# A change to a kernel

A Trainium2 kernel in raw Bass. Each change is traced through the code before it is run; then its result is given, and at the end why.

## The inputs

From the reference program:

~~~python
kernel_name = 'mk_flamingo_gated_d1_seqx_r4_4ac406'
~~~

The reference program's inputs, by name, type and shape:

~~~text
x: float32 [128, 128, 256]
ctx_1024: float32 [128, 128, 256]
fside_Bx16xSxS2_0: float32 [128, 16, 128, 128]
g_xattn: float32 [1]
g_ffn: float32 [1]
L0_xattn_Wq: float32 [256, 256]
L0_xattn_bq: float32 [256]
L0_xattn_Aq: float32 [8, 256]
L0_xattn_Bq: float32 [256, 8]
L0_xattn_Wk: float32 [256, 256]
L0_xattn_bk: float32 [256]
L0_xattn_Ak: float32 [8, 256]
L0_xattn_Bk: float32 [256, 8]
L0_xattn_Wv: float32 [256, 256]
L0_xattn_bv: float32 [256]
L0_xattn_Av: float32 [8, 256]
L0_xattn_Bv: float32 [256, 8]
L0_ffn_Wg: float32 [256, 8]
L0_ffn_bg: float32 [8]
L0_ffn_W1: float32 [8, 256, 256]
L0_ffn_b1: float32 [8, 256]
L0_ffn_W2: float32 [8, 256, 256]
L0_ffn_b2: float32 [8, 256]
~~~

## The kernel

This version passes the check below. Parts that the changes do not touch are left out, as marked.

~~~python
from contextlib import ExitStack
import concourse.bass as bass
from concourse import mybir
F32 = mybir.dt.float32
I32 = mybir.dt.int32
BF16 = mybir.dt.bfloat16
ALU = mybir.AluOpType
ACT = mybir.ActivationFunctionType
AX = mybir.AxisListType
P = 128
N = 128
HID = 256
KC = HID // P
HEADS = 16
# ... lines 15 to 19 left out
TOKENS = N * P
U = 8
FT = 256
HALVES = FT // P
# ... lines 24 to 26 left out
LIST = EXPERTS * TOKENS + TILES * FT
PAIRS = [(0, 0), (0, 1), (0, 2), (1, 0), (1, 1), (2, 0)]
ROWS = D * len(PAIRS)
CELL = 32
# ... lines 31 to 35 left out
class At:
    def __init__(self, i, k, width):
        self.i, self.k, self.width = i, k, width
    def slot(self, m):
        return self.k % m
    def n(self, mul=1, add=0):
        v = self.k * mul + add
        return self.i * (self.width * mul) + v
    def per(self, m, mul=1, add=0):
        v = (self.k // m) * mul + add
        return self.i * (self.width // m * mul) + v
    def minus(self, lag):
        return At(self.i, self.k - lag, self.width)
    def reached(self, least):
        return not isinstance(self.i, int) or self.i * self.width + self.k >= least
# ... lines 51 to 59 left out
def flamingo_block(nc, x, ctx_in, bias, g_xattn, g_ffn, wqT, bq, aq, bqT, wkT, bk, ak, bkT, wvT, bv, av, bvT,
                   wg, bg, w1, w2, b2, consts, row_consts, ids_const, out):
    ctx = ExitStack()
    with ctx:
        def sb(name, shape, dt=F32):
            return ctx.enter_context(nc.sbuf_tensor(name, shape, dt))
        def sem(name):
            return ctx.enter_context(nc.semaphore(name))
        x2_dram = nc.dram_tensor("x2_dram", (TOKENS, HID), F32, kind="Internal").ap()
        list_dram = nc.dram_tensor("list_dram", (LIST, 1), I32, kind="Internal").ap()
# ... lines 70 to 76 stand in the diff
        iota = cst[:, C_IOTA:C_IOTA + 32].rearrange("p (j e) -> p j e", e=EXPERTS)
        ebase = cst[:, C_BASE:C_BASE + 32].rearrange("p (j e) -> p j e", e=EXPERTS)
        W = {w: sb(f"w{w}", [P, KC, HID]) for w in "qkv"}
        A = {w: sb(f"a{w}", [RANK, HID]) for w in "qkv"}
        B = {w: sb(f"b{w}", [RANK, HID]) for w in "qkv"}
        bq_col = sb("bq_col", [P, KC])
        bk_col = sb("bk_col", [P, KC])
        bv_row = sb("bv_row", [1, HID])
# ... lines 85 to 88 left out
        x_sb = sb("x_sb", [P, 8, HID])
        ctx_sb = sb("ctx_sb", [P, 4, HID])
        sc = sb("sc", [P, 4, HEADS * P])
        xn = sb("xn", [P, 2, HID])
        XT = sb("XT", [P, 2, 2 * KC, 2 * P])
        F = {w: sb(f"f{w}", [P, KC * 2 * P]) for w in "qk"}
        REST = {w: sb(f"rest{w}", [P, KC * 2 * P]) for w in "qk"}
        PART = {w: sb(f"part{w}", [P, 3, KC * 2 * P], BF16) for w in "qk"}
        ST = {w: sb(f"st{w}", [ROWS, 2, HEADS, 2 * P], BF16) for w in "qk"}
        V = sb("V", [P, 8, HEADS, CELL])
        PT = sb("PT", [P, 2, HEADS * P])
        OT = sb("OT", [P, HEADS // 4 * P])
        negmax = sb("negmax", [P, 2, HEADS])
        rden = sb("rden", [P, HEADS])
        x2 = sb("x2", [P, 2, HID])
        xn2 = sb("xn2", [P, 2, HID])
        x2T = sb("x2T", [P, 2, KC, P])
        st, mv = sb("st", [P, 2, 6]), sb("mv", [P, 2, 2])
        ve, rs = sb("ve", [P, 2, 1]), sb("rs", [P, 2, 1])
        L = sb("L", [P, 4, EXPERTS])
        lmax, key, pick = sb("lmax", [P, 4]), sb("key", [P, 4, EXPERTS]), sb("pick", [P, 4])
        OH = sb("OH", [P, 4, EXPERTS])
# ... lines 111 to 117 stand in the diff
        zero8 = sb("zero8", [1, EXPERTS])
        end = sb("end", [1, EXPERTS])
        past = sb("past", [1, TILES, EXPERTS])
        ptn = sb("ptn", [1, TILES, EXPERTS])
        e_f, s_f, b_f, ec_f = (sb(t, [1, TILES]) for t in ("e_f", "s_f", "b_f", "ec_f"))
        tile_e = sb("tile_e", [1, TILES], I32)
        tile_b = sb("tile_b", [1, TILES], I32)
        ids = sb("ids", [P, 8, HALVES], I32)
        idc = sb("idc", [P, 4, HALVES], I32)
        old_sc = sc[:].rearrange("p s c -> p (s c)")
        xg = old_sc[:, 0:8 * FT * KC].rearrange("p (s a h) -> p s a h", s=8, a=HALVES)
        w2_sb = old_sc[:, 8 * FT * KC:12 * FT * KC].rearrange("p (s w) -> p s w", s=4)
        xgn = sb("xgn", [P, 2, HALVES, HID])
        xgT = sb("xgT", [P, 2, KC, FT])
        hT = sb("hT", [P, 2, KC, FT])
        w1_sb = sb("w1_sb", [P, 4, KC * HID + KC])
        b2_sb = sb("b2_sb", [1, 4, HID])
        stg, mvg = sb("stg", [P, HALVES, 6]), sb("mvg", [P, HALVES, 2])
        veg, rsg = sb("veg", [P, HALVES]), sb("rsg", [P, HALVES])
        og = sb("og", [P, 2, HALVES, HID])
        bank = [ctx.enter_context(nc.psum_tensor(f"bank{i}", [P, 512], F32)) for i in range(8)]
        b_s, b_t = bank[0:2], bank[2:4]
        b_o, b_x, b_vk, b_q = bank[4], bank[5], bank[6], bank[7]
# ... lines 141 to 143 left out
        s_set = sem("s_set")
        s_list0 = sem("s_list0")
        s_setp, s_setd, s_seta, s_setg = sem("s_setp"), sem("s_setd"), sem("s_seta"), sem("s_setg")
        x_in = [sem(f"x_in{i}") for i in range(8)]
        ctx_inn = [sem(f"ctx_in{i}") for i in range(4)]
        bias_in = [sem(f"bias_in{i}") for i in range(4)]
        st_ok, mv_ok = [sem(f"st_ok{i}") for i in range(2)], [sem(f"mv_ok{i}") for i in range(2)]
        ve_ok, rs_ok, xn_ok, xn2_ok = (sem(t) for t in ("ve_ok", "rs_ok", "xn_ok", "xn2_ok"))
        xt_ready, xt_evac = sem("xt_ready"), sem("xt_evac")
        v_ready, v_evac = sem("v_ready"), sem("v_evac")
        q_ready, q_evac, k_ready, k_evac = sem("q_ready"), sem("q_evac"), sem("k_ready"), sem("k_evac")
        p0_ok, p1_ok, rest_ok, p2_ok = sem("p0_ok"), sem("p1_ok"), sem("rest_ok"), sem("p2_ok")
        qk_in = [sem(f"qk_in{i}") for i in range(2)]
        s_ready, s_used, max_ok, sub_ok = sem("s_ready"), sem("s_used"), sem("max_ok"), sem("sub_ok")
        tr_ready, pt_ready = sem("tr_ready"), sem("pt_ready")
        o_ready, o_used = sem("o_ready"), sem("o_used")
        ot_ready, ot_evac = sem("ot_ready"), sem("ot_evac")
        rden_ok, x2_ok = sem("rden_ok"), sem("x2_ok")
        x2_out = [sem(f"x2_out{i}") for i in range(2)]
        x2t_ready, x2t_evac = sem("x2t_ready"), sem("x2t_evac")
        l_ok, lmax_ok, lt_ok, key_ok, pick_ok, oh_ok, cnt0_ok, cnt_ok = (
            sem(t) for t in ("l_ok", "lmax_ok", "lt_ok", "key_ok", "pick_ok", "oh_ok", "cnt0_ok", "cnt_ok"))
        ids4_ok, ids4_next = sem("ids4_ok"), sem("ids4_next")
        pos_ok, where_ok, slotf_ok, slot_ok, ids_out = (
            sem(t) for t in ("pos_ok", "where_ok", "slotf_ok", "slot_ok", "ids_out"))
        c_ready, s_tab, tab_ok = sem("c_ready"), sem("s_tab"), sem("tab_ok")
        ids_in = [sem(f"ids_in{i}") for i in range(8)]
        w1_in = [sem(f"w1_in{i}") for i in range(4)]
        w2_in = [sem(f"w2_in{i}") for i in range(4)]
        idc_ok = sem("idc_ok")
        xg_in = [sem(f"xg_in{i}") for i in range(8)]
        stg_ok, mvg_ok, veg_ok, rsg_ok, xgn_ok = (sem(t) for t in ("stg_ok", "mvg_ok", "veg_ok", "rsg_ok", "xgn_ok"))
        gt_ready, gt_evac, h_ready, h_ok, y_ready, og_ok = (
            sem(t) for t in ("gt_ready", "gt_evac", "h_ready", "h_ok", "y_ready", "og_ok"))
        og_out = [sem(f"og_out{i}") for i in range(2)]
        SETUP_DMAS = 20
        x_seq = x.rearrange("(a n) s h -> n s (a h)", a=1)
        ctx_seq = ctx_in.rearrange("(a n) s h -> n s (a h)", a=1)
# ... lines 182 to 189 stand in the diff
        def seq(i, k, lag):
            t = At(i, k - lag, U)
            if isinstance(i, int) and not 0 <= i * U + k - lag < N:
                return None
            return t
        def tile(i, k, lag):
            t = At(i, k - lag, FU)
            if isinstance(i, int) and not 0 <= i * FU + k - lag < TILES:
                return None
            return t
        def norms_at(i, k):
            which = [n for n, lag in enumerate((-5, 2)) if seq(i, k, lag)]
            return (which[0], which[-1] + 1) if which else None
        @block.sync
        def _(sp):
            def load(dst, src):
                sp.dma_start(dst, src).then_inc(s_set, 16)
            load(cst[:], consts)
            load(row[:], row_consts)
            load(ids4[:], ids_const)
# ... lines 210 to 221 left out
            sp.wait_ge(s_setg, 1)
            sp.dma_start(list_dram.rearrange("(p c) o -> p (c o)", p=P), empty[:]).then_inc(s_list0, 16)
            def step(i, k):
                t = seq(i, k, -6)
                if t:
                    if t.reached(4):
                        sp.wait_ge(xt_ready, t.n(1, -3))
                        sp.nop(nofuse=True)
                    sp.dma_start(ctx_sb[:, t.slot(4), :], ctx_seq[t.n()]).then_inc(ctx_inn[t.slot(4)], 16)
                    if t.reached(8):
                        sp.wait_ge(x2_ok, t.n(1, -7))
                        sp.nop(nofuse=True)
                        sp.wait_ge(xn_ok, t.n(1, -7))
                        sp.nop(nofuse=True)
                    sp.dma_start(x_sb[:, t.slot(8), :], x_seq[t.n()]).then_inc(x_in[t.slot(8)], 16)
                t = seq(i, k, -2)
                if t and t.slot(2) == 0:
                    pair = t.k // 2 % 2
                    sp.wait_ge(p2_ok, t.per(2, 2, 2))
                    sp.nop(nofuse=True)
                    if t.reached(4):
                        sp.wait_ge(s_ready, t.n(4, -8))
                    sp.nop(nofuse=True)
                    for w, which in (("q", 0), ("k", 1)):
                        for r, parts in enumerate(PAIRS):
                            sp.dma_start(ST[w][D * r:D * r + D, pair].rearrange("d (h c) t -> d h (c t)", c=KC),
                                         PART[w][:, parts[which], :]).then_inc(qk_in[pair], 16)
                t = seq(i, k, 2)
                if t:
                    sp.wait_ge(x2_ok, t.n(1, 1))
                    sp.nop(nofuse=True)
                    sp.dma_start(x2_seq[t.n()], x2[:, t.slot(2), :]).then_inc(x2_out[t.slot(2)], 16)
                t = seq(i, k, -3)
                if t:
                    if t.reached(4):
                        sp.wait_ge(tr_ready, t.n(4, -12))
                        sp.nop(nofuse=True)
                    for h in range(0, HEADS, 8):
                        sp.dma_start(sc[:, t.slot(4), h * P:(h + 8) * P].rearrange("p (h k) -> p h k", h=8),
                                     bias_seq[t.n(), :, h:h + 8, :]).then_inc(bias_in[t.slot(4)], 16)
            run_steps(sp, FIRST, LAST, U, LOOP, step)
            for q in x2_out:
                sp.wait_ge(q, 16 * (N // 2))
            sp.wait_ge(ids_out, 16 * N)
            sp.wait_ge(tab_ok, 1)
            def fstep(i, k):
                t = tile(i, k, -5)
                if t:
                    if t.reached(8):
                        sp.wait_ge(og_out[t.slot(2)], t.per(2, 16 * HALVES, -48 * HALVES))
                        sp.nop(nofuse=True)
                    b = sp.value_load(tile_b[0:1, bass.ds(t.n(), 1)], min_val=0, max_val=LIST - FT)
                    sp.dma_start(ids[:, t.slot(8), :],
                                 list_dram[bass.ds(b, FT), :].rearrange("(p a) o -> p (a o)", p=P)
                                 ).then_inc(ids_in[t.slot(8)], 16)
                t = tile(i, k, -2)
                if t:
                    if t.reached(4):
                        sp.wait_ge(y_ready, t.n(1, -3))
                        sp.nop(nofuse=True)
                    e = sp.value_load(tile_e[0:1, bass.ds(t.n(), 1)], min_val=0, max_val=EXPERTS - 1)
                    sp.dma_start(w1_sb[:, t.slot(4)], w1[e]).then_inc(w1_in[t.slot(4)], 16)
                    sp.dma_start(w2_sb[:, t.slot(4)], w2[e]).then_inc(w2_in[t.slot(4)], 16)
                    sp.dma_start(b2_sb[:, t.slot(4)], b2[bass.ds(e, 1), :]).then_inc(w2_in[t.slot(4)], 16)
            run_steps(sp, FFIRST, FLAST, FU, FLOOP, fstep)
            for q in og_out:
                sp.wait_ge(q, 16 * HALVES * TILES // 2)
        @block.gpsimd
        def _(pool):
            nc.gpsimd.memset(empty[:], NO_TOKEN).then_inc(s_setg, 1)
            nc.gpsimd.memset(V[:], 1.0).then_inc(s_setg, 1)
            pool.wait_ge(s_setd, 9)
            pool.wait_ge(s_list0, 16)
            def subtract_max(t, h):
                pool.wait_ge(max_ok, t.n(2, h + 1))
# ... lines 297 to 334 stand in the diff
            def fstep(i, k):
                t = tile(i, k, -3)
                if t:
                    pool.wait_ge(idc_ok, t.n(1, 1))
                    if t.reached(8):
                        pool.wait_ge(og_ok, t.n(1, -7))
                    pool.nop(nofuse=True)
                    for a in range(HALVES):
                        nc.gpsimd.indirect_dma_start(
# ... lines 344 to 354 stand in the diff
                    pool.nop(nofuse=True)
                    for a in range(HALVES):
                        nc.gpsimd.indirect_dma_start(
# ... lines 358 to 363 stand in the diff
            mm = nc.tensor.matmul
            pe.wait_ge(s_set, 16 * SETUP_DMAS)
            for n, w in enumerate("qkv"):
                for c in range(KC):
                    ins = mm(bank[n][:, c * HID:(c + 1) * HID], A[w][:, c * P:(c + 1) * P], B[w][:],
                             start=True, stop=True)
            ins.then_inc(s_setp, 1)
            pe.wait_ge(s_setd, 9)
            def scores(t, q):
                pair, tok = t.k // 2 % 2, P * t.slot(2)
                if q == 0 and t.slot(2) == 0:
                    pe.wait_ge(qk_in[pair], t.per(4, 32 * len(PAIRS), 32 * len(PAIRS)))
                if q >= 2 or t.reached(1):
                    pe.wait_ge(s_used, t.n(4, q - 1))
                for h in range(4 * q, 4 * q + 4):
                    col = h % 8 * KC + h // 8
                    ins = mm(b_s[q % 2][:, P * (h % 4):P * (h % 4) + P], ST["q"][:, pair, col, tok:tok + P],
                             ST["k"][:, pair, col, tok:tok + P], start=True, stop=True)
                ins.then_inc(s_ready, 1)
            def turn(t, q):
                if q % 2 == 0:
                    pe.wait_ge(sub_ok, t.n(2, q // 2 + 1))
                if q >= 2 or t.reached(1):
                    pe.wait_ge(pt_ready, t.n(4, q - 1))
                for h in range(4):
                    o = 512 * q + P * h
# ... lines 390 to 396 stand in the diff
                if prev:
                    turn(prev, 0)
                if fin:
                    pe.wait_ge(pt_ready, fin.n(4, 4))
                    if fin.reached(1):
                        pe.wait_ge(ot_evac, fin.n())
                    pe.wait_ge(xt_evac, nxt.n() if nxt else N)
                    for h in range(HEADS):
                        j = h % 4
                        ins = mm(b_x[CELL * j:CELL * j + CELL, P * (h // 4):P * (h // 4) + P],
# ... lines 407 to 416 stand in the diff
                if fin:
                    pe.wait_ge(ot_evac, fin.n(1, 1))
                    for g in range(HEADS // 4):
                        ins = nc.tensor.transpose(b_o[:, P * g:P * g + P], OT[:, P * g:P * g + P], ident)
                if gate:
                    pe.wait_ge(x2t_evac, gate.n(1, 1))
                    for c in range(KC):
                        ins = mm(log_ps, x2T[:, gate.slot(2), c, :], wg_sb[:, c, :],
                                 start=(c == 0), stop=(c == KC - 1))
                grp = seq(i, k, 5)
                if grp and grp.slot(4) == 3:
                    pe.wait_ge(cnt_ok, grp.per(4, 4, 4))
                    mm(pos_ps, tri, OH[:], start=True, stop=False)
                    ins = mm(pos_ps, ones, CNT[:, 0:4, :], start=False, stop=True)
                if ins:
                    ins.then_inc(o_ready, 1)
                if nxt:
                    pe.wait_ge(xn_ok, nxt.n(1, 1))
                    pe.wait_ge(ctx_inn[nxt.slot(4)], nxt.per(4, 16, 16))
                    if nxt.reached(1):
                        pe.wait_ge(xt_evac, nxt.n())
                    if fin:
                        pe.wait_ge(ot_evac, fin.n(1, 1))
                    for c in range(KC):
                        nc.tensor.transpose(b_x[:, c * P:c * P + P],
                                            xn[:, nxt.slot(2), c * P:c * P + P], ident)
                    for c in range(KC):
                        ins = nc.tensor.transpose(b_x[:, (KC + c) * P:(KC + c) * P + P],
                                                  ctx_sb[:, nxt.slot(4), c * P:c * P + P], ident)
                    ins.then_inc(xt_ready, 1)
                if cur:
# ... lines 448 to 462 stand in the diff
                    if nxt.reached(1):
                        pe.wait_ge(v_evac, nxt.n())
                    if nxt.reached(2):
                        pe.wait_ge(k_evac, nxt.per(2))
                    mm(b_vk[:, 0:HID], ones[0:1, :], bv_row[:], start=True, stop=False)
                    for c in range(KC):
                        ins = mm(b_vk[:, 0:HID], XT[:, pair, KC + c, tok:tok + P], W["v"][:, c, :],
                                 start=False, stop=(c == KC - 1))
                    ins.then_inc(v_ready, 1)
                if cur:
                    scores(cur, 3)
                if prev:
                    turn(prev, 3)
                if nxt and nxt.slot(2) == 1:
                    if nxt.reached(2):
                        pe.wait_ge(q_evac, nxt.per(2))
                    if old:
                        pe.wait_ge(x2t_evac, old.n(1, 1))
                    for o in range(KC):
                        for c in range(KC):
# ... lines 483 to 494 stand in the diff
            def fstep(i, k):
                t = tile(i, k, 0)
                if t:
                    pe.wait_ge(gt_evac, t.n(1, 1))
                    pe.wait_ge(w1_in[t.slot(4)], t.per(4, 16, 16))
                    if t.reached(2):
                        pe.wait_ge(h_ok, t.n(1, -1))
                    for o in range(KC):
                        for c in range(KC):
                            ins = mm(bank[2 + t.slot(2)][:, FT * o:FT * o + FT],
                                     w1_sb[:, t.slot(4), c * HID + o * P:c * HID + o * P + P],
                                     xgT[:, t.slot(2), c, :], start=(c == 0), stop=(c == KC - 1))
                    ins.then_inc(h_ready, 1)
                t = tile(i, k, 1)
                if t:
                    pe.wait_ge(h_ok, t.n(1, 1))
                    pe.wait_ge(w2_in[t.slot(4)], t.per(4, 32, 32))
                    if t.reached(2):
                        pe.wait_ge(og_ok, t.n(1, -1))
                    for a in range(HALVES):
                        y_half = bank[6 + t.slot(2)][:, HID * a:HID * a + HID]
                        mm(y_half, ones[0:1, :], b2_sb[:, t.slot(4), :], start=True, stop=False)
                        for c in range(KC):
                            ins = mm(y_half, hT[:, t.slot(2), c, a * P:a * P + P],
                                     w2_sb[:, t.slot(4), c * HID:c * HID + HID], start=False, stop=(c == KC - 1))
                    ins.then_inc(y_ready, 1)
                t = tile(i, k, -1)
                if t:
                    pe.wait_ge(xgn_ok, t.n(HALVES, HALVES))
                    if t.reached(2):
                        pe.wait_ge(gt_evac, t.n(1, -1))
                    for c in range(KC):
                        for a in range(HALVES):
                            o = c * FT + a * P
                            ins = nc.tensor.transpose(bank[t.slot(2)][:, o:o + P],
                                                      xgn[:, t.slot(2), a, c * P:c * P + P], ident)
                    ins.then_inc(gt_ready, 1)
            run_steps(pe, FFIRST, FLAST, FU, FLOOP, fstep)
        @block.scalar
        def _(act):
            act.wait_ge(s_set, 16 * SETUP_DMAS)
# ... lines 536 to 558 stand in the diff
                    if nxt.reached(4):
# ... lines 560 to 577 stand in the diff
                        act.wait_ge(ot_ready, nxt.n(1, -7))
# ... lines 579 to 600 stand in the diff
                if t:
                    act.wait_ge(h_ready, t.n(1, 1))
                    if t.reached(2):
                        act.wait_ge(y_ready, t.n(1, -1))
                    for o in range(KC):
                        ins = nc.scalar.activation(hT[:, t.slot(2), o, :],
                                                   bank[2 + t.slot(2)][:, FT * o:FT * o + FT], ACT.Gelu,
                                                   bias=w1_sb[:, t.slot(4), KC * HID + o:KC * HID + o + 1])
                    ins.then_inc(h_ok, 1)
                t = tile(i, k, -1)
                if t:
                    act.wait_ge(gt_ready, t.n(1, 1))
                    if t.reached(2):
                        act.wait_ge(h_ready, t.n(1, -1))
                    nc.scalar.copy(xgT[:, t.slot(2)], bank[t.slot(2)][:].rearrange("p (c t) -> p c t", t=FT)
# ... lines 616 to 618 left out
        def _(dve):
# ... lines 620 to 622 left out
            for n, w in enumerate("qkv"):
                nc.vector.scalar_tensor_tensor(out=W[w][:], in0=bank[n][:].rearrange("p (c h) -> p c h", c=KC),
                                               scalar=LORA, in1=W[w][:], op0=ALU.mult, op1=ALU.add).then_inc(s_setd, 1)
# ... lines 626 to 628 left out
            nc.vector.tensor_scalar(W["q"][:], W["q"][:], D ** -0.5, None, ALU.mult).then_inc(s_setd, 1)
            nc.vector.tensor_scalar(bq_col[:], bq_col[:], D ** -0.5, None, ALU.mult).then_inc(s_setd, 1)
            nc.vector.tensor_scalar(W["v"][:], W["v"][:], tg[:, 0:1], None, ALU.mult).then_inc(s_setd, 1)
            nc.vector.tensor_scalar(bv_row[:], bv_row[:], tg[0:1, 0:1], None, ALU.mult).then_inc(s_setd, 1)
            dve.wait_ge(s_setd, 9)
            def row_apply(src, dst, mv, rs, rs_s, done, at, free=None):
                dve.wait_ge(rs_s, at)
                if free:
                    dve.wait_ge(*free)
                nc.vector.tensor_scalar(dst, src, mv[:, 0:1], rs, ALU.subtract, ALU.mult).then_inc(done, 1)
            def add_bias(t, q):
                if q == 0:
                    dve.wait_ge(bias_in[t.slot(4)], t.per(4, 32, 32))
# ... lines 642 to 652 left out
            def step(i, k):
                cur, done, gate, ahead = seq(i, k, 0), seq(i, k, 2), seq(i, k, 4), seq(i, k, -5)
                here = At(i, k, U)
                if cur:
                    add_bias(cur, 0)
                    add_bias(cur, 1)
                    row_max(cur, 0)
                if here.reached(2) and (gate or done or seq(i, k, 5)):
                    dve.wait_ge(o_ready, here.n(1, -1))
                    if gate:
                        if gate.slot(4) == 0 and gate.reached(4):
                            dve.wait_ge(oh_ok, gate.per(4))
                        ins = nc.vector.tensor_tensor(L[:, gate.slot(4), :], log_ps, bg_all[:], ALU.add)
                        ins.then_inc(l_ok, 1)
                    grp = seq(i, k, 5)
                    if grp and grp.slot(4) == 3:
                        g = grp.per(4, 1, 1)
                        if grp.reached(7):
                            dve.wait_ge(ids4_next, grp.per(4))
                        ins = nc.vector.tensor_tensor(where[:], pos_ps, ebase, ALU.add)
                        ins.then_inc(pos_ok, 1)
                        dve.wait_ge(pos_ok, g)
                        nc.vector.tensor_tensor(where[:], where[:], OH[:], ALU.mult).then_inc(where_ok, 1)
# ... lines 676 to 685 stand in the diff
                        nc.vector.reciprocal(rden[:], o_ps[:, :, D]).then_inc(rden_ok, 1)
                        dve.wait_ge(rden_ok, done.n(1, 1))
                        if done.reached(2):
                            dve.wait_ge(x2_out[done.slot(2)], done.per(2, 16))
                        y = x2[:, done.slot(2), :]
                        nc.vector.tensor_tensor(y.rearrange("p (h d) -> p h d", d=D), o_ps[:, :, 0:D],
                                                rden[:].unsqueeze(2).broadcast_to([P, HEADS, D]),
                                                ALU.mult).then_inc(o_used, 1)
                        dve.wait_ge(o_used, here.n(1, -1))
                        nc.vector.tensor_tensor(y, y, x_sb[:, done.slot(8), :], ALU.add).then_inc(x2_ok, 1)
                    else:
                        if gate:
                            dve.wait_ge(l_ok, gate.n(1, 1))
                        dve.sem_inc(o_used, 1)
                norms = []
                if ahead:
                    norms.append((0, ahead, x_sb[:, ahead.slot(8), :]))
                    dve.wait_ge(x_in[ahead.slot(8)], ahead.per(8, 16, 16))
# ... lines 704 to 726 left out
                if gate and gate.slot(4) == 3:
                    g = gate.per(4, 1, 1)
                    dve.wait_ge(l_ok, gate.n(1, 1))
# ... lines 730 to 744 left out
                    for j in range(4):
                        nc.vector.tensor_tensor(CNT[:, j + 1, :], CNT[:, j, :], OH[:, j, :], ALU.add).then_inc(cnt_ok, 1)
                        dve.wait_ge(cnt_ok, gate.per(4, 4, j + 1))
            run_steps(dve, FIRST, LAST, U, LOOP, step)
            made = [0]
            def link(ins):
                made[0] += 1
                ins.then_inc(s_tab, 1)
                dve.wait_ge(s_tab, made[0])
            M = TOKENS // FT
            dve.wait_ge(c_ready, 1)
            link(nc.vector.tensor_copy(cnt[:], b_o[0:1, 0:EXPERTS]))
            link(nc.vector.tensor_tensor(over[:], cnt[:].unsqueeze(2).broadcast_to([1, EXPERTS, M]),
# ... lines 758 to 760 left out
            link(nc.vector.tensor_tensor(past[:], row[:, R_J:R_J256].rearrange("p (j e) -> p j e", e=EXPERTS),
                                         end[:].unsqueeze(1).broadcast_to([1, TILES, EXPERTS]), ALU.is_ge))
            link(nc.vector.tensor_tensor(ptn[:], past[:], nt[:].unsqueeze(1).broadcast_to([1, TILES, EXPERTS]),
# ... lines 764 to 766 left out
            link(nc.vector.scalar_tensor_tensor(out=b_f[:], in0=s_f[:], scalar=float(-FT), in1=row[:, R_J256:R_END],
                                                op0=ALU.mult, op1=ALU.add))
            link(nc.vector.scalar_tensor_tensor(out=b_f[:], in0=e_f[:], scalar=float(TOKENS), in1=b_f[:],
                                                op0=ALU.mult, op1=ALU.add))
            link(nc.vector.tensor_scalar(ec_f[:], e_f[:], float(EXPERTS - 1), None, ALU.min))
# ... lines 772 to 790 stand in the diff
                    if t.reached(2):
                        dve.wait_ge(og_out[t.slot(2)], t.per(2, 16 * HALVES))
                    nc.vector.scalar_tensor_tensor(out=og[:, t.slot(2)].rearrange("p a h -> p (a h)"),
# ... lines 794 to 799 stand in the diff
                    for a in range(HALVES):
                        nc.vector.bn_stats(stg[:, a, :], xg[:, t.slot(8), a, :]).then_inc(stg_ok, 1)
                    for a in range(HALVES):
                        dve.wait_ge(stg_ok, t.n(HALVES, a + 1))
                        dve.nop(nofuse=True)
# ... lines 805 to 810 stand in the diff
    import concourse.bacc as bacc
    from concourse.bass_utils import run_bass_kernel_spmd
    a = {k: np.ascontiguousarray(v) for k, v in inputs.items()}
    def chunks(m):
        return np.ascontiguousarray(m.reshape(KC, P, -1).transpose(1, 0, 2))
    arrays = {
        "x": a["x"], "ctx_in": a["ctx_1024"], "bias": a["fside_Bx16xSxS2_0"],
        "g_xattn": a["g_xattn"].reshape(1), "g_ffn": a["g_ffn"].reshape(1),
    }
    def heads_inside(m):
        return np.ascontiguousarray(m.reshape(-1, KC, 8, D).transpose(0, 1, 3, 2).reshape(-1, HID))
    for w in "qkv":
# ... lines 823 to 825 left out
        b = b.reshape(1, HID) if w == "v" else b
# ... lines 827 to 857 left out
~~~

## The check

Each version is built for the chip and then run in the instruction-level simulator with its race detector on. The run must end, and the outputs must be finite and agree with the reference within bounds. A version can fail by a data race, a semaphore race, a deadlock, NaN or inf, wrong values, a read of memory that it has not written, or a refusal by the build. The simulator fills memory that was never written with NaN and refuses most reads of bytes that still belong to an earlier tile.

## Change 1, to the kernel above

~~~diff
--- before.py
+++ after.py
@@ -70,7 +70,7 @@
         cst = sb("cst", [P, C_END])
         row = sb("row", [1, R_END])
         ids4 = sb("ids4", [P, 4])
-        ids4_i = sb("ids4_i", [P, 4], I32)
+        ids4_i = sb("ids4_i", [P, 2, 4], I32)
         empty = sb("empty", [P, LIST // P], I32)
         ident, tri, ones = cst[:, C_ID:C_ID + P], cst[:, C_TRI:C_TRI + P], cst[:, C_ONE:C_ONE + P]
         minus_half = cst[:, C_HALF:C_HALF + 1]
@@ -111,7 +111,7 @@
         CNT = sb("CNT", [P, 5, EXPERTS])
         where = sb("where", [P, 4, EXPERTS])
         slot_f = sb("slot_f", [P, 4])
-        slot_i = sb("slot_i", [P, 4], I32)
+        slot_i = sb("slot_i", [P, 2, 4], I32)
         cnt = sb("cnt", [1, EXPERTS])
         over = sb("over", [1, EXPERTS, TOKENS // FT])
         nt = sb("nt", [1, EXPERTS])
@@ -182,8 +182,8 @@
         bias_seq = bias.rearrange("n h q k -> n q h k")
         x2_seq = x2_dram.rearrange("(n s) h -> n s h", s=P)
         out_rows = out.rearrange("n s h -> (n s) h")
-        LOOP = (1, N // U - 1)
-        FIRST, LAST = -6, N + 5
+        LOOP = (2, N // U - 1)
+        FIRST, LAST = -6, N + 8
         FLOOP = (1, TILES // FU - 1)
         FFIRST, FLAST = -5, TILES + 1
         block = ctx.enter_context(nc.Block())
@@ -297,38 +297,46 @@
                 s = sc[:, t.slot(4), 1024 * h:1024 * h + 1024].rearrange("p (h k) -> p h k", h=8)
                 m = negmax[:, t.slot(2), 8 * h:8 * h + 8].unsqueeze(2).broadcast_to([P, 8, P])
                 nc.gpsimd.tensor_tensor(s, s, m, ALU.add).then_inc(sub_ok, 1)
+            def rest(t, n):
+                w = "qk"[n]
+                pool.wait_ge(p0_ok, t.per(2, 2, n + 1))
+                if t.reached(2):
+                    pool.wait_ge(p2_ok, t.per(2, 2, n - 1))
+                nc.gpsimd.tensor_tensor(REST[w][:], F[w][:], PART[w][:, 0, :], ALU.subtract).then_inc(rest_ok, 1)
+            def last_part(t, n):
+                w = "qk"[n]
+                pool.wait_ge(p1_ok, t.per(2, 2, n + 1))
+                nc.gpsimd.tensor_tensor(PART[w][:, 2, :], REST[w][:], PART[w][:, 1, :],
+                                        ALU.subtract).then_inc(p2_ok, 1)
             def step(i, k):
                 cur, late = seq(i, k, 0), seq(i, k, -2)
-                if late and late.slot(2) == 0:
-                    for n, w in enumerate("qk"):
-                        pool.wait_ge(p0_ok, late.per(2, 2, n + 1))
-                        if late.reached(2):
-                            pool.wait_ge(p2_ok, late.per(2, 2))
-                        nc.gpsimd.tensor_tensor(REST[w][:], F[w][:], PART[w][:, 0, :],
-                                                ALU.subtract).then_inc(rest_ok, 1)
+                split = late and late.slot(2) == 0
+                if split:
+                    rest(late, 0)
                 if cur:
                     subtract_max(cur, 0)
+                if split:
+                    rest(late, 1)
                 norms = norms_at(i, k)
                 if norms:
                     a, b = norms
                     pool.wait_ge(ve_ok, At(i, k, U).n(1, 6))
                     nc.gpsimd.tensor_tensor(rs[:, a:b, 0], ve[:, a:b, 0], minus_half.broadcast_to([P, b - a]),
                                             ALU.pow).then_inc(rs_ok, 1)
-                if late and late.slot(2) == 0:
-                    for n, w in enumerate("qk"):
-                        pool.wait_ge(p1_ok, late.per(2, 2, n + 1))
-                        nc.gpsimd.tensor_tensor(PART[w][:, 2, :], REST[w][:], PART[w][:, 1, :],
-                                                ALU.subtract).then_inc(p2_ok, 1)
+                if split:
+                    last_part(late, 0)
                 if cur:
                     subtract_max(cur, 1)
-                t = seq(i, k, 6)
-                if t and t.slot(4) == 3:
+                if split:
+                    last_part(late, 1)
+                t = seq(i, k, 9)
+                if t:
                     pool.wait_ge(slot_ok, t.per(4, 1, 1))
                     pool.nop(nofuse=True)
-                    for j in range(4):
-                        nc.gpsimd.indirect_dma_start(
-                            list_dram, bass.IndirectOffsetOnAxis(ap=slot_i[:, j:j + 1], axis=0),
-                            ids4_i[:, j:j + 1], None).then_inc(ids_out, 16)
+                    g, j = t.k // 4 % 2, t.slot(4)
+                    nc.gpsimd.indirect_dma_start(
+                        list_dram, bass.IndirectOffsetOnAxis(ap=slot_i[:, g, j:j + 1], axis=0),
+                        ids4_i[:, g, j:j + 1], None).then_inc(ids_out, 16)
             run_steps(pool, FIRST, LAST, U, LOOP, step)
             for q in x2_out:
                 pool.wait_ge(q, 16 * (N // 2))
@@ -344,11 +352,6 @@
                             xg[:, t.slot(8), a, :], None, x2_dram,
                             bass.IndirectOffsetOnAxis(ap=idc[:, t.slot(4), a:a + 1], axis=0)
                         ).then_inc(xg_in[t.slot(8)], 16)
-                t = tile(i, k, -2)
-                if t:
-                    pool.wait_ge(veg_ok, t.n(1, 1))
-                    nc.gpsimd.tensor_tensor(rsg[:], veg[:], minus_half.broadcast_to([P, HALVES]),
-                                            ALU.pow).then_inc(rsg_ok, 1)
                 t = tile(i, k, 2)
                 if t:
                     pool.wait_ge(og_ok, t.n(1, 1))
@@ -358,6 +361,11 @@
                             out_rows, bass.IndirectOffsetOnAxis(ap=ids[:, t.slot(8), a:a + 1], axis=0),
                             og[:, t.slot(2), a, :], None, bounds_check=TOKENS - 1, oob_is_err=False
                         ).then_inc(og_out[t.slot(2)], 16)
+                t = tile(i, k, -2)
+                if t:
+                    pool.wait_ge(veg_ok, t.n(1, 1))
+                    nc.gpsimd.tensor_tensor(rsg[:], veg[:], minus_half.broadcast_to([P, HALVES]),
+                                            ALU.pow).then_inc(rsg_ok, 1)
             run_steps(pool, FFIRST, FLAST, FU, FLOOP, fstep)
         @block.tensor
         def _(pe):
@@ -390,7 +398,7 @@
                     ins = nc.tensor.transpose(b_t[q % 2][:, P * h:P * h + P], sc[:, t.slot(4), o:o + P], ident)
                 ins.then_inc(tr_ready, 1)
             def step(i, k):
-                nxt, cur, prev, fin, old, gate = (seq(i, k, lag) for lag in (-4, 0, 1, 2, 3, 4))
+                nxt, late, cur, prev, fin, old, gate = (seq(i, k, lag) for lag in (-4, -2, 0, 1, 2, 3, 4))
                 here = At(i, k, U)
                 if cur:
                     scores(cur, 0)
@@ -407,10 +415,27 @@
                                  V[:, fin.slot(8), h, :], PT[:, fin.slot(2), P * h:P * h + P],
                                  start=True, stop=True, tile_position=(0, CELL * j))
                     ins.then_inc(ot_ready, 1)
+                if late and late.slot(2) == 0:
+                    pair = late.k // 2 % 2
+                    pe.wait_ge(v_evac, late.n(1, 2))
+                    for o in range(KC):
+                        for c in range(KC):
+                            ins = mm(b_vk[:, 256 * o:256 * o + 256], W["k"][:, c, o * P:o * P + P],
+                                     XT[:, pair, KC + c, :], start=(c == 0), stop=(c == KC - 1))
+                    ins.then_inc(k_ready, 1)
                 if cur:
                     scores(cur, 1)
                 if prev:
                     turn(prev, 1)
+                if old:
+                    pe.wait_ge(xn2_ok, old.n(1, 1))
+                    if old.reached(1):
+                        pe.wait_ge(x2t_evac, old.n())
+                    pe.wait_ge(q_evac, nxt.per(2) if nxt else N // 2)
+                    for c in range(KC):
+                        ins = nc.tensor.transpose(b_q[:, c * P:c * P + P],
+                                                  xn2[:, old.slot(2), c * P:c * P + P], ident)
+                    ins.then_inc(x2t_ready, 1)
                 ins = None
                 if here.reached(3):
                     pe.wait_ge(o_used, here.n(1, -2))
@@ -448,15 +473,6 @@
                     scores(cur, 2)
                 if prev:
                     turn(prev, 2)
-                if old:
-                    pe.wait_ge(xn2_ok, old.n(1, 1))
-                    if old.reached(1):
-                        pe.wait_ge(x2t_evac, old.n())
-                    pe.wait_ge(q_evac, nxt.per(2) if nxt else N // 2)
-                    for c in range(KC):
-                        ins = nc.tensor.transpose(b_q[:, c * P:c * P + P],
-                                                  xn2[:, old.slot(2), c * P:c * P + P], ident)
-                    ins.then_inc(x2t_ready, 1)
                 if nxt:
                     pair, tok = nxt.k // 2 % 2, P * nxt.slot(2)
                     pe.wait_ge(xt_evac, nxt.n(1, 1))
@@ -483,12 +499,6 @@
                             ins = mm(b_q[:, 256 * o:256 * o + 256], W["q"][:, c, o * P:o * P + P],
                                      XT[:, pair, c, :], start=(c == 0), stop=(c == KC - 1))
                     ins.then_inc(q_ready, 1)
-                    pe.wait_ge(v_evac, nxt.n(1, 1))
-                    for o in range(KC):
-                        for c in range(KC):
-                            ins = mm(b_vk[:, 256 * o:256 * o + 256], W["k"][:, c, o * P:o * P + P],
-                                     XT[:, pair, KC + c, :], start=(c == 0), stop=(c == KC - 1))
-                    ins.then_inc(k_ready, 1)
             run_steps(pe, FIRST, LAST, U, LOOP, step)
             pe.wait_ge(o_used, N + 3)
             mm(b_o[:, 0:EXPERTS], ones, CNT[:, 4, :], start=True, stop=True).then_inc(c_ready, 1)
@@ -536,23 +546,49 @@
             nc.scalar.activation(tg[:], g_raw[:], ACT.Tanh).then_inc(s_seta, 1)
             act.wait_ge(s_setd, 9)
             act.wait_ge(s_setg, 2)
+            def project(t, n):
+                w, ps, ready, evac, col = (("q", b_q, q_ready, q_evac, bq_col),
+                                           ("k", b_vk, k_ready, k_evac, bk_col))[n]
+                act.wait_ge(ready, t.per(2, 1, 1))
+                if t.reached(2):
+                    act.wait_ge(rest_ok, t.per(2, 2, n - 1))
+                    act.wait_ge(qk_in[(t.k // 2 + 1) % 2], t.minus(2).per(4, 32 * len(PAIRS), 32 * len(PAIRS)))
+                for o in range(KC):
+                    ins = nc.scalar.activation(F[w][:, 256 * o:256 * o + 256], ps[:, 256 * o:256 * o + 256],
+                                               ACT.Identity, bias=col[:, o:o + 1])
+                ins.then_inc(evac, 1)
+                act.wait_ge(evac, t.per(2, 1, 1))
+                nc.scalar.copy(PART[w][:, 0, :], F[w][:]).then_inc(p0_ok, 1)
+            def second_part(t, n):
+                w = "qk"[n]
+                act.wait_ge(rest_ok, t.per(2, 2, n + 1))
+                nc.scalar.copy(PART[w][:, 1, :], REST[w][:]).then_inc(p1_ok, 1)
+            def probs(t, q):
+                act.wait_ge(tr_ready, t.n(4, q + 1))
+                if q == 0 and t.reached(2):
+                    act.wait_ge(ot_ready, t.n(1, -1))
+                nc.scalar.activation(PT[:, t.slot(2), 512 * q:512 * q + 512], b_t[q % 2][:],
+                                     ACT.Exp).then_inc(pt_ready, 1)
             def step(i, k):
                 nxt, late, prev, fin, old = (seq(i, k, lag) for lag in (-4, -2, 1, 2, 3))
-                def probs(q):
-                    act.wait_ge(tr_ready, prev.n(4, q + 1))
-                    if q == 0 and prev.reached(2):
-                        act.wait_ge(ot_ready, prev.n(1, -1))
-                    nc.scalar.activation(PT[:, prev.slot(2), 512 * q:512 * q + 512], b_t[q % 2][:],
-                                         ACT.Exp).then_inc(pt_ready, 1)
+                split = late and late.slot(2) == 0
                 if prev:
-                    probs(0)
+                    probs(prev, 0)
                 if fin:
                     act.wait_ge(ot_ready, fin.n(1, 1))
                     if fin.reached(1):
                         act.wait_ge(o_ready, fin.n())
                     nc.scalar.copy(OT[:], b_x[:]).then_inc(ot_evac, 1)
+                if split:
+                    project(late, 1)
                 if prev:
-                    probs(1)
+                    probs(prev, 1)
+                if old:
+                    act.wait_ge(x2t_ready, old.n(1, 1))
+                    if old.reached(2):
+                        act.wait_ge(o_ready, old.n())
+                    nc.scalar.copy(x2T[:, old.slot(2)], b_q[:, 0:HID].rearrange("p (c t) -> p c t", t=P)
+                                   ).then_inc(x2t_evac, 1)
                 if nxt:
                     pair, tok = nxt.k // 2 % 2, P * nxt.slot(2)
                     act.wait_ge(xt_ready, nxt.n(1, 1))
@@ -560,18 +596,12 @@
                         act.wait_ge(k_ready, nxt.per(2, 1, -1))
                     nc.scalar.copy(XT[:, pair, :, tok:tok + P],
                                    b_x[:].rearrange("p (c t) -> p c t", t=P)).then_inc(xt_evac, 1)
-                if late and late.slot(2) == 0:
-                    for n, w in enumerate("qk"):
-                        act.wait_ge(rest_ok, late.per(2, 2, n + 1))
-                        nc.scalar.copy(PART[w][:, 1, :], REST[w][:]).then_inc(p1_ok, 1)
+                if split:
+                    second_part(late, 0)
                 if prev:
-                    probs(2)
-                if old:
-                    act.wait_ge(x2t_ready, old.n(1, 1))
-                    if old.reached(2):
-                        act.wait_ge(o_ready, old.n(1, 1))
-                    nc.scalar.copy(x2T[:, old.slot(2)], b_q[:, 0:HID].rearrange("p (c t) -> p c t", t=P)
-                                   ).then_inc(x2t_evac, 1)
+                    probs(prev, 2)
+                if split:
+                    second_part(late, 1)
                 if nxt:
                     act.wait_ge(v_ready, nxt.n(1, 1))
                     if nxt.reached(8):
@@ -579,22 +609,9 @@
                     nc.scalar.copy(V[:, nxt.slot(8), :, 0:D],
                                    b_vk[:, 0:HID].rearrange("p (h d) -> p h d", d=D)).then_inc(v_evac, 1)
                 if prev:
-                    probs(3)
+                    probs(prev, 3)
                 if nxt and nxt.slot(2) == 1:
-                    for n, (w, ps, ready, evac, col) in enumerate((("q", b_q, q_ready, q_evac, bq_col),
-                                                                   ("k", b_vk, k_ready, k_evac, bk_col))):
-                        act.wait_ge(ready, nxt.per(2, 1, 1))
-                        if nxt.reached(2):
-                            act.wait_ge(rest_ok, nxt.per(2, 2))
-                            act.wait_ge(qk_in[(nxt.k // 2 + 1) % 2],
-                                        nxt.minus(2).per(4, 32 * len(PAIRS), 32 * len(PAIRS)))
-                        for o in range(KC):
-                            ins = nc.scalar.activation(F[w][:, 256 * o:256 * o + 256],
-                                                       ps[:, 256 * o:256 * o + 256],
-                                                       ACT.Identity, bias=col[:, o:o + 1])
-                        ins.then_inc(evac, 1)
-                        act.wait_ge(evac, nxt.per(2, 1, 1))
-                        nc.scalar.copy(PART[w][:, 0, :], F[w][:]).then_inc(p0_ok, 1)
+                    project(nxt.minus(1), 0)
             run_steps(act, FIRST, LAST, U, LOOP, step)
             def fstep(i, k):
                 t = tile(i, k, 0)
@@ -676,10 +693,10 @@
                         dve.wait_ge(where_ok, g)
                         nc.vector.tensor_reduce(slot_f[:], where[:], AX.X, ALU.add).then_inc(slotf_ok, 1)
                         dve.wait_ge(slotf_ok, g)
-                        if grp.reached(7):
-                            dve.wait_ge(ids_out, grp.per(4, 64))
-                        nc.vector.tensor_copy(ids4_i[:], ids4[:]).then_inc(ids4_ok, 1)
-                        nc.vector.tensor_copy(slot_i[:], slot_f[:]).then_inc(slot_ok, 1)
+                        if grp.reached(11):
+                            dve.wait_ge(ids_out, grp.per(4, 64, -64))
+                        nc.vector.tensor_copy(ids4_i[:, grp.k // 4 % 2, :], ids4[:]).then_inc(ids4_ok, 1)
+                        nc.vector.tensor_copy(slot_i[:, grp.k // 4 % 2, :], slot_f[:]).then_inc(slot_ok, 1)
                         dve.wait_ge(ids4_ok, g)
                         nc.vector.tensor_scalar(ids4[:], ids4[:], float(4 * P), None, ALU.add).then_inc(ids4_next, 1)
                     if done:
@@ -772,19 +789,6 @@
             link(nc.vector.tensor_copy(tile_e[:], ec_f[:]))
             nc.vector.tensor_copy(tile_b[:], b_f[:]).then_inc(tab_ok, 1)
             def fstep(i, k):
-                t = tile(i, k, -4)
-                if t:
-                    dve.wait_ge(ids_in[t.slot(8)], t.per(8, 16, 16))
-                    if t.reached(4):
-                        dve.wait_ge(xg_in[(t.k + 4) % 8], t.minus(4).per(8, 32, 32))
-                    nc.vector.tensor_scalar(idc[:, t.slot(4), :], ids[:, t.slot(8), :], float(TOKENS - 1), None,
-                                            ALU.min).then_inc(idc_ok, 1)
-                t = tile(i, k, -1)
-                if t:
-                    for a in range(HALVES):
-                        row_apply(xg[:, t.slot(8), a, :], xgn[:, t.slot(2), a, :], mvg[:, a, :], rsg[:, a:a + 1],
-                                  rsg_ok, xgn_ok, t.n(1, 1),
-                                  (gt_ready, t.n(1, -1)) if a == 0 and t.reached(2) else None)
                 t = tile(i, k, 2)
                 if t:
                     dve.wait_ge(y_ready, t.n(1, 1))
@@ -794,6 +798,12 @@
                                                    in0=bank[6 + t.slot(2)][:], scalar=tg[:, 1:2],
                                                    in1=xg[:, t.slot(8)].rearrange("p a h -> p (a h)"),
                                                    op0=ALU.mult, op1=ALU.add).then_inc(og_ok, 1)
+                t = tile(i, k, -1)
+                if t:
+                    for a in range(HALVES):
+                        row_apply(xg[:, t.slot(8), a, :], xgn[:, t.slot(2), a, :], mvg[:, a, :], rsg[:, a:a + 1],
+                                  rsg_ok, xgn_ok, t.n(1, 1),
+                                  (gt_ready, t.n(1, -1)) if a == 0 and t.reached(2) else None)
                 t = tile(i, k, -2)
                 if t:
                     dve.wait_ge(xg_in[t.slot(8)], t.per(8, 32, 32))
@@ -805,6 +815,13 @@
                         nc.vector.bn_aggr(mvg[:, a, :], stg[:, a, :]).then_inc(mvg_ok, 1)
                     dve.wait_ge(mvg_ok, t.n(HALVES, HALVES))
                     nc.vector.tensor_scalar(veg[:], mvg[:, :, 1], EPS, None, ALU.add).then_inc(veg_ok, 1)
+                t = tile(i, k, -4)
+                if t:
+                    dve.wait_ge(ids_in[t.slot(8)], t.per(8, 16, 16))
+                    if t.reached(4):
+                        dve.wait_ge(xg_in[(t.k + 4) % 8], t.minus(4).per(8, 32, 32))
+                    nc.vector.tensor_scalar(idc[:, t.slot(4), :], ids[:, t.slot(8), :], float(TOKENS - 1), None,
+                                            ALU.min).then_inc(idc_ok, 1)
             run_steps(dve, FFIRST, FLAST, FU, FLOOP, fstep)
 def kernel(**inputs):
     import numpy as np
~~~

### Trace

1. The hunks in diff order.
- `ids4_i` and `slot_i` become [P, 2, 4], two slots by group parity.
- `LOOP` starts at 2, `LAST` becomes N + 8.
- Pool: REST and PART work is split into `rest` and `last_part` around `subtract_max`, with `p2_ok` waits at n - 1. List scatters go from four per group at lag 6 to one per step at lag 9.
- Pool `fstep`: the rsg block moves below the output scatter.
- PE: the K projection (b_vk) moves from the end of a step to the next step (lag -2). The `x2t` transposes (b_q) move up before the o block.
- ACT: `project`, `second_part` and `probs` become helpers. Q projects at the end of a step, K in the next. The x2T copy moves up and its `o_ready` wait drops from `old.n(1, 1)` to `old.n()`.
- DVE: the `ids_out` wait becomes `grp.per(4, 64, -64)` from index 11. The `fstep` blocks run in order 2, -1, -2, -4.

2. Bounds. The body of `run_steps` is left out. Formerly lag 6 served index N-1 at step N+5, equal to the old `LAST`, so the bound reads as inclusive. Now lag 9 serves N-1 at N+8. With N = 128 and U = 8 the loop is i = 2..14. At i=2, k=0 lag 9 gives index 7, whereas i=1 would give -1, so the new start is needed. The smallest symbolic `grp` with slot 3 is 11 (16 - 5), which agrees with `reached(11)` being taken as true.

3. K projection. For pair p, V of index 2p+1 is evacuated at step 2p-3. K runs at step 2p-2 behind `pe.wait_ge(v_evac, late.n(1, 2))`, value 2p+2, so b_vk is free. The next V, index 2p+2, waits for `k_evac` at p+1, which `project(late, 1)` supplies in that step. XT of pair p is rewritten for index 2p+4 at step 2p after `k_ready` p+1. The buffer and the bank are both covered.

4. Split counts. ACT raises `p0_ok` to 2p+1 for Q, then 2p+2 for K. `rest(t, n)` waits for 2p+n+1, and for `p2_ok` 2p+n-1, the last part of the same w in the previous pair. `project` waits for `rest_ok` 2p+n-1, so the old F has been read, and for `qk_in` of the previous pair, so PART has left. `project(nxt.minus(1), 0)` uses index 2p, whose `per(2, ...)` values equal those of 2p+1. Nothing is off by one.

5. Deadlock among these? ACT at step 2p-2 needs `k_ready`, which PE raises after the OT matmul. PE there needs `pt_ready` of `fin` and `v_evac`, both of the previous step. Pool's `rest(late, 1)` then needs `p0_ok` from that `project`, and `last_part` needs `second_part`, which needs `rest_ok`. The XT copy in between needs `xt_ready`, whose PE predecessors are scores 1 and turn 1. No cycle shows in the printed lines.

6. x2T with the weaker wait. `o_ready` stands at s-1 after PE step s (first raised at step 2). ACT at step s writes the slot of `old` = s-3, last read by the gate for s-5 at PE step s-1, worth `o_ready` s-2. The new value s-3 no longer covers that reader. Does another wait cover it? `act.wait_ge(x2t_ready, old.n(1, 1))` is met by transposes that PE issues at step s, behind that gate matmul. The Trainium skill's TensorE page states that matmuls start and end in program order, so this wait closes the hazard. For b_q, the moved transposes wait for `q_evac` `nxt.per(2)`: at s = 2p-2 that is p+1, which is Q of pair p evacuated.

7. FFN order. DVE at fstep s does og for s-2, applies to s+1, makes statistics for s+2, then idc for s+4. The apply waits for `rsg_ok` s+2 before `veg` is rewritten for s+2. Pool at fstep s gathers s+3, scatters s-2 after `og_ok` s-1, then computes rsg after `veg_ok` s+3. DVE reaches both without needing anything later from Pool in that step, so this ends without a cycle.

8. List scatter, data side. Group G is copied by DVE at step 4G+8 into slot G % 2. Pool issues `slot_i[:, g, j:j + 1]` for index 4G+j at step 4G+j+9, after `slot_ok` G+1. Both index expressions yield G % 2, since 8i adds an even group number. The `ids4_i` copy precedes the `slot_i` copy as before.

9. List scatter, reuse. Before rewriting slot G % 2, DVE must know that the four scatters of G-2 are finished. The line is `dve.wait_ge(ids_out, grp.per(4, 64, -64))`, value 64(G-1). For G = 2 that is 64, meant as group 0. Can another group's increments meet it? Every scatter increments the one `ids_out` by 16. At DVE step 16 (G = 2), Pool may have issued group 1's scatters, at Pool steps 13, 14, 15 and 16.

10. Does anything hold group 1 until group 0 has landed? Pool's block waits only for `slot_ok` at G+1 = 2. DVE raised that at step 12, for G = 1, with no `ids_out` wait since 7 is below 11. In the middle, for G = 10, DVE waits for 576 (groups 0 to 8). Group 9's issue depended on `slot_ok` 10, behind a wait for 512 (groups 0 to 7). So groups 8 and 9 can be in flight together, and 576 can be a mix: part of group 8 missing, part of group 9 counted.

11. Is there queue order to save it? All of them are indirect DMAs on Pool's queue. The Trainium skill's DMA page says DMAs through the same engine are not ordered in completion, and warns that two DMAs in flight on one semaphore can fill each other's count, asking for one semaphore per in-flight slot. The old wait, 64G with four scatters per group, asked for everything issued so far and so was exact. The new one is not. The `slot_i` and `ids4_i` rewrite behind it is then unordered with group G-2's reads too, but the ambiguous wait comes first.

12. Contrast with `og_out`, which also waits with a lag: DVE's own `og_out` wait before og of the next same-parity tile keeps tile t-6 from being issued before t-8 has landed. No such link exists for `ids_out`.

13. Weighing. The projection, x2T and FFN moves hold. The finding is the `ids_out` wait, inexact from G = 2 onwards, with increments from two groups able to meet it. The values would most likely still be right in a benign schedule, so the forecast is a report from the race detector on the semaphore. The remaining doubt is whether the detector orders Pool's scatters on one queue.

Verdict before the run: it fails with a semaphore race (chance of passing: 24 in 100).

### Result

The version failed with a semaphore race.

~~~text
SemaphoreRace: DVE (I-8965) waits for semaphore $174 ids_out >= 64, which can be met by Pool (I-2122) (incremented it to 16), Pool (I-2143) (incremented it to 32), Pool (I-2154) (incremented it to 48), Pool (I-2175) (incremented it to 64) and also by Pool (I-2175) (incremented it to 64), Pool (I-2186) (incremented it to 80), Pool (I-2207) (incremented it to 96), Pool (I-2218) (incremented it to 112): on hardware the wait may pass after either.
~~~

## Trying a fix

Steps 9 to 11 found this. The DVE wait `ids_out >= 64` is the one for G = 2. I-2122, I-2143, I-2154 and I-2175 are group 0's four scatters; I-2186, I-2207 and I-2218, up to 112, are group 1's first three, already in flight. Each slot parity needs its own count.

~~~diff
--- before.py
+++ after.py
@@ -165,6 +165,7 @@
             sem(t) for t in ("l_ok", "lmax_ok", "lt_ok", "key_ok", "pick_ok", "oh_ok", "cnt0_ok", "cnt_ok"))
         ids4_ok, ids4_next = sem("ids4_ok"), sem("ids4_next")
-        pos_ok, where_ok, slotf_ok, slot_ok, ids_out = (
-            sem(t) for t in ("pos_ok", "where_ok", "slotf_ok", "slot_ok", "ids_out"))
+        pos_ok, where_ok, slotf_ok, slot_ok = (
+            sem(t) for t in ("pos_ok", "where_ok", "slotf_ok", "slot_ok"))
+        ids_out = [sem(f"ids_out{i}") for i in range(2)]
         c_ready, s_tab, tab_ok = sem("c_ready"), sem("s_tab"), sem("tab_ok")
         ids_in = [sem(f"ids_in{i}") for i in range(8)]
@@ -263,5 +264,6 @@
             for q in x2_out:
                 sp.wait_ge(q, 16 * (N // 2))
-            sp.wait_ge(ids_out, 16 * N)
+            for q in ids_out:
+                sp.wait_ge(q, 16 * (N // 2))
             sp.wait_ge(tab_ok, 1)
             def fstep(i, k):
@@ -337,5 +339,5 @@
                     nc.gpsimd.indirect_dma_start(
                         list_dram, bass.IndirectOffsetOnAxis(ap=slot_i[:, g, j:j + 1], axis=0),
-                        ids4_i[:, g, j:j + 1], None).then_inc(ids_out, 16)
+                        ids4_i[:, g, j:j + 1], None).then_inc(ids_out[g], 16)
             run_steps(pool, FIRST, LAST, U, LOOP, step)
             for q in x2_out:
@@ -695,5 +697,5 @@
                         dve.wait_ge(slotf_ok, g)
                         if grp.reached(11):
-                            dve.wait_ge(ids_out, grp.per(4, 64, -64))
+                            dve.wait_ge(ids_out[grp.k // 4 % 2], grp.per(8, 64))
                         nc.vector.tensor_copy(ids4_i[:, grp.k // 4 % 2, :], ids4[:]).then_inc(ids4_ok, 1)
                         nc.vector.tensor_copy(slot_i[:, grp.k // 4 % 2, :], slot_f[:]).then_inc(slot_ok, 1)
~~~

Group G waits for 64 * (G // 2) on its parity, exactly the groups G-2, G-4 and so on. Group G itself raises that semaphore only after `slot_ok`, behind the wait, so no other set can meet it. Each parity ends at 16 * 64, which the sync engine awaits. One more semaphore is used, and a fault in the moved projection or FFN blocks could still have been hidden, though the printed waits cover them. Chance of passing: 85 in 100.

The patched version deadlocked.

~~~text
DeadlockException: Deadlock detected!
simulate(): machine quiescent with 24 timeline(s) still parked — deadlock:
  core 0 I-10734: parked on DeviceAcquire { device: Engine { engine: Activation, component: WAIT_STAGE }, role: OTHER, parts: DeviceParts { mask: 65535, mode: 0 } }
  core 0 I-2593: parked on SemWait { wait: SyncWait { sync_type: semaphore, id: 195, ant_name: Some("idc_ok"), wait_mode: sem_ge_imm, wait_value: Some(1), wait_reg: None }, receive_overhead_ns: 8 }
  core 0 I-6303: parked on SemWait { wait: SyncWait { sync_type: semaphore, id: 151, ant_name: Some("o_used"), wait_mode: sem_ge_imm, wait_value: Some(132), wait_reg: None }, receive_overhead_ns: 12 }
  core 0 I-7958: parked on SemWait { wait: SyncWait { sync_type: semaphore, id: 209, ant_name: Some("gt_ready"), wait_mode: sem_ge_imm, wait_value: Some(1), wait_reg: None }, receive_overhead_ns: 8 }
[cut]
~~~

### A second try, on top of the first

The semaphore race is gone, and a deadlock that it hid now shows. The printed message, cut after four timelines, has I-6303 waiting for `o_used >= 132`. That is PE's `pe.wait_ge(o_used, here.n(1, -2))` at step 134. DVE raises `o_used` only under `gate or done or seq(i, k, 5)`, at steps 2 to 132, so it ends at 131 = N + 3. With the old `LAST` of N + 5, step 133 asked for exactly 131. The change's `LAST = N + 8` added steps 134 to 136, which ask for 132 to 134. PE never reaches `c_ready`, so the table, `idc_ok` and `gt_ready` never come. The list scatter at lag 9 needs the longer tail, so PE must skip the wait in steps without work for that block, under the same lags as DVE.

~~~diff
--- before.py
+++ after.py
@@ -440,5 +440,5 @@
                     ins.then_inc(x2t_ready, 1)
                 ins = None
-                if here.reached(3):
+                if here.reached(3) and (fin or gate or seq(i, k, 5)):
                     pe.wait_ge(o_used, here.n(1, -2))
                 if fin:
~~~

From step 133 on PE has no `fin`, `gate` or lag 5 work, so nothing there needs the wait, and the final `o_used` wait for N + 3 still covers the last DVE read. Steps 3 to 132 and the symbolic loop keep their waits. The other printed waits that count by `here` stand under such guards. The FFN order has now to run for the first time, and a left-out tail wait could still hang. Chance of passing: 86 in 100.

The patched version passed the check.

The run confirms that the race and the deadlock are gone and that outputs stay within bounds; the patched version was not run on a chip. Both patches cure: one more semaphore and one guard, with both slots and the lag 9 scatters kept. No hunk of change 1 was tested alone. "PE must skip the wait" is too strong: a rework that raises `o_used` in the added steps would also serve. "Each slot parity needs its own count" is too strong as well: a Pool wait for all scatters of one group before the first of the next would also make the count exact. That `LAST` is inclusive rests on the body of `run_steps`, which is left out; the passing run bears it out, since the sync engine waits for 64 scatters of each parity and the last is issued at step N + 8.

## Why change 1 failed

For a wait for at least a count on a DMA semaphore, an increment that it did not count is safe only when ordered after the wait or after the counted increments. The three of group 1 that the message lists are ordered after neither. Before the change, `grp.per(4, 64)` asked for every scatter issued so far, so no mixture could meet it.

The second rule is that a wait may not ask for more increments than the program makes. The old `LAST` of N + 5 kept PE's unguarded wait within DVE's N + 3.

The race rule is the message's, and the Trainium skill's DMA page agrees: two DMAs in flight on one semaphore can fill each other's count. A chip could therefore overwrite `slot_i` and `ids4_i` under an unfinished scatter (not run).

The trace in hindsight. Steps 9 to 11 decided the race, with the right cause.

Step 9 is false in "at Pool steps 13, 14, 15 and 16". At step 16 Pool first waits for `ve_ok` 22, which DVE likely raises after this `ids_out` wait, in partly unprinted lines. Likely only the scatters of 13, 14 and 15 can be in flight there, matching the three group 1 increments listed. Step 5's list of the PE predecessors of `xt_ready` is incomplete: after turn 1 PE also issues the moved `x2t` transposes and the o block, whose waits the step does not weigh.

The trace missed the second fault, which the first try's run showed as a deadlock. Step 2 checked the new `LAST` for the lag 9 scatter and the loop bounds, but did not recount PE's `o_used` wait in the added steps.

Step 13's doubt is settled: the detector does not order these scatters' increments.

To carry over. When a wait on a DMA semaphore is relaxed to lag one group behind, check whether a later group can already be incrementing that semaphore; if it can, give each in-flight slot its own, or order the later group's increments after the counted ones or after the wait. When a step range is lengthened, recount every unconditional wait in the added steps.
